# A change to a kernel

A Trainium2 kernel in raw Bass. Each change is traced through the code before it is run; then its result is given, and at the end why.

## The inputs

The reference program's inputs, by name, type and shape:

~~~text
L0_attn_inputs: float32 [1, 2048, 128]
L0_attn_Wq: float32 [128, 128]
L0_attn_bq: float32 [128]
L0_attn_Wk: float32 [128, 128]
L0_attn_bk: float32 [128]
L0_attn_Wv: float32 [128, 128]
L0_attn_bv: float32 [128]
L0_attn_Wo: float32 [128, 128]
L0_attn_bo: float32 [128]
L0_ffn_in_proj_w: float32 [384, 128]
L0_ffn_in_proj_b: float32 [384]
L0_ffn_out_proj_w: float32 [128, 128]
L0_ffn_out_proj_b: float32 [128]
L0_ffn_gate_w: float32 [8, 128]
L0_ffn_gate_b: float32 [8]
L0_ffn_expert_w: float32 [8, 128, 128]
L0_ffn_expert_b: float32 [8, 128]
L0_ffn_ln1_w: float32 [128]
L0_ffn_ln1_b: float32 [128]
L0_ffn_ln2_w: float32 [128]
L0_ffn_ln2_b: float32 [128]
L1_attn_norm_w: float32 [128]
L1_attn_in_proj_w: float32 [772, 128]
L1_attn_conv_w: float32 [512, 4]
L1_attn_conv_b: float32 [512]
L1_attn_dt_bias: float32 [4]
L1_attn_A_log: float32 [4]
L1_attn_D: float32 [4]
L1_attn_ssm_norm_w: float32 [256]
L1_attn_out_proj_w: float32 [128, 256]
L1_attn_post_norm_w: float32 [128]
L1_attn_gate_w: float32 [344, 128]
L1_attn_up_w: float32 [344, 128]
L1_attn_down_w: float32 [128, 344]
L1_ffn_gate_w: float32 [16, 128]
L1_ffn_expert_bias: float32 [16]
L1_ffn_w_gate: float32 [16, 128, 128]
L1_ffn_w_up: float32 [16, 128, 128]
L1_ffn_w_down: float32 [16, 128, 128]
L1_ffn_shared_gate_w: float32 [128, 128]
L1_ffn_shared_up_w: float32 [128, 128]
L1_ffn_shared_down_w: float32 [128, 128]
~~~

## The kernel

This version passes the check below. Parts that the changes do not touch are left out, as marked.

~~~python
from contextlib import ExitStack
import numpy as np
import concourse.bass as bass
from concourse import mybir
F32 = mybir.dt.float32
BF16 = mybir.dt.bfloat16
ALU = mybir.AluOpType
ACT = mybir.ActivationFunctionType
AX_X = mybir.AxisListType.X
P = 128
S = 2048
E = 128
NT = S // P
NB = S // 512
H = 16
D = E // H
SCALE = float(D) ** -0.5
HG = 4
NG = H // HG
NEG = -1.0e30
PAIRS = [(a, b) for a in range(3) for b in range(3)]
SCORE_ROWS = len(PAIRS) * D
OP_ROWS = 96
SHIFT_ROW = OP_ROWS - 3
NE = 8
# ... lines 26 to 62 left out
for _name, _n in (("ident", P), ("mask_qk", P), ("mask_kq", P), ("upto", P), ("after", P), ("ones", P),
# ... lines 64 to 67 left out
class Core:
    def __init__(self, nc):
        self.nc, self.sems = nc, []
    def sem(self, name):
        self.sems.append(self.nc.alloc_semaphore(name=name))
        return self.sems[-1]
# ... lines 74 to 77 left out
    def sb(self, ctx, name, shape, dt=F32):
        return ctx.enter_context(self.nc.sbuf_tensor(name, shape, dt))
# ... lines 80 to 95 left out
def load_stage(g, aps):
# ... lines 97 to 99 left out
    g.parts_dram = nc.dram_tensor("qk_parts", (2, 3, P, S), BF16, kind="Internal").ap()
    with nc.Block() as block:
        @block.sync
        def _(sp):
            sp.dma_start(g.X[:], aps["x"].rearrange("(t p) e -> p t e", p=P)).then_inc(loaded, 16)
            sp.dma_start(g.K[:], aps["consts"]).then_inc(loaded, 16)
            sp.dma_start(g.C[:], aps["cols"]).then_inc(loaded, 16)
            sp.dma_start(g.R[:], aps["rows"].partition_broadcast(P)).then_inc(loaded, 16)
            sp.dma_start(g.W[:], aps["weights"]).then_inc(loaded, 16)
            sp.wait_ge(loaded, 80)
        @block.gpsimd
        def _(pool):
            pool.memset(g.half[:], -0.5).then_inc(const_ready, 1)
# ... lines 113 to 118 left out
def project_stage(g, pre, wq, wk, wv, bq, bk, bv, rope):
    nc = g.nc
    with ExitStack() as ctx:
        XT = g.sb(ctx, pre + "XT", [P, S])
        XR = g.sb(ctx, pre + "XR", [P, NT, E]) if rope else None
        XRT = g.sb(ctx, pre + "XRT", [P, S]) if rope else XT
        SN = g.sb(ctx, pre + "SN", [P, NT, E]) if rope else None
        CS = g.sb(ctx, pre + "CS", [P, NT, E]) if rope else None
        QKF = g.sb(ctx, pre + "QKF", [P, 2, S])
        parts = g.sb(ctx, pre + "parts", [P, 2, 3, S], BF16)
# ... lines 129 to 135 left out
        v_ps, v_sb = g.sem(pre + "v_ps"), g.sem(pre + "v_sb")
        sent = g.sem(pre + "parts_sent")
        with nc.Block() as block:
            @block.sync
            def _(sp):
                if rope:
                    sp.dma_start(CS[:], g.aps["rope_cos"].rearrange("(t p) e -> p t e", p=P)).then_inc(trig, 16)
                    sp.dma_start(SN[:], g.aps["rope_sin"].rearrange("(t p) e -> p t e", p=P)).then_inc(trig, 16)
                for w in range(2):
                    for c in range(3):
                        if c < 2:
                            sp.wait_ge(high, 2 * w + c + 1)
                        else:
                            sp.wait_ge(rest, 2 * w + 2)
                        sp.dma_start(g.parts_dram[w, c], parts[:, w, c, :]).then_inc(sent, 16)
                sp.wait_ge(sent, 6 * 16)
            @block.tensor
            def _(pe):
                for t in range(NT):
                    pe.transpose(ps[:, t // 4, P * (t % 4):P * (t % 4) + P], g.X[:, t, :],
                                 g.k("ident")).then_inc(xt_ps, 1)
                if rope:
                    pe.wait_ge(roped, 3)
                    for t in range(NT):
                        pe.transpose(ps[:, 4 + t // 4, P * (t % 4):P * (t % 4) + P], XR[:, t, :],
                                     g.k("ident")).then_inc(xrt_ps, 1)
                    pe.wait_ge(xrt_sb, NB)
                pe.wait_ge(xt_sb, NB)
                for w, wt in ((0, wq), (1, wk)):
                    for b in range(NB):
                        pe.matmul(ps[:, 4 * w + b, :], g.w(wt), XRT[:, 512 * b:512 * b + 512],
                                  start=True, stop=True).then_inc(qk_ps, 1)
                pe.wait_ge(qk_sb, 1)
                for t in range(NT):
                    pe.matmul(ps[:, t // 4, P * (t % 4):P * (t % 4) + P], XT[:, P * t:P * t + P],
                              g.w(wv), start=True, stop=True).then_inc(v_ps, 1)
            @block.scalar
            def _(act):
                for b in range(NB):
                    act.wait_ge(xt_ps, 4 * b + 4)
                    nc.scalar.copy(XT[:, 512 * b:512 * b + 512], ps[:, b, :]).then_inc(xt_sb, 1)
                if rope:
                    for b in range(NB):
                        act.wait_ge(xrt_ps, 4 * b + 4)
                        nc.scalar.copy(XRT[:, 512 * b:512 * b + 512], ps[:, 4 + b, :]).then_inc(xrt_sb, 1)
                for w, bias in ((0, bq), (1, bk)):
                    act.wait_ge(qk_ps, NB * (w + 1))
                    nc.scalar.activation(QKF[:, w, :], ps[:, 4 * w:4 * w + 4, :], ACT.Identity,
                                         bias=g.c(bias)).then_inc(qk_sb, 1)
                for w in range(2):
                    act.wait_ge(qk_sb, w + 1)
                    nc.scalar.copy(parts[:, w, 0, :], QKF[:, w, :]).then_inc(high, 1)
                    act.wait_ge(rest, 2 * w + 1)
                    nc.scalar.copy(parts[:, w, 1, :], QKF[:, w, :]).then_inc(high, 1)
            @block.vector
            def _(dve):
                if rope:
                    dve.wait_ge(trig, 32)
                    pair = g.X[:].rearrange("p t (i two) -> p (t i) two", two=2)
                    sw = XR[:].rearrange("p t (i two) -> p (t i) two", two=2)
                    sn = SN[:].rearrange("p t (i two) -> p (t i) two", two=2)
                    dve.tensor_tensor(sw[:, :, 0:1], pair[:, :, 1:2], sn[:, :, 0:1], ALU.mult)
                    dve.tensor_tensor(sw[:, :, 1:2], pair[:, :, 0:1], sn[:, :, 1:2],
                                      ALU.mult).then_inc(roped, 1)
                    dve.tensor_tensor(CS[:], g.X[:], CS[:], ALU.mult).then_inc(roped, 1)
                    dve.wait_ge(roped, 2)
                    dve.tensor_tensor(XR[:], XR[:], CS[:], ALU.add).then_inc(roped, 1)
                for w in range(2):
                    dve.wait_ge(high, 2 * w + 1)
                    dve.tensor_tensor(QKF[:, w, :], QKF[:, w, :], parts[:, w, 0, :],
                                      ALU.subtract).then_inc(rest, 1)
                    dve.wait_ge(high, 2 * w + 2)
                    dve.tensor_tensor(parts[:, w, 2, :], QKF[:, w, :], parts[:, w, 1, :],
                                      ALU.subtract).then_inc(rest, 1)
                dve.wait_ge(v_ps, NT)
                dve.tensor_tensor(g.V[:], ps[:, 0:4, :].rearrange("p b (q e) -> p (b q) e", e=E),
                                  over_tiles(g.r(bv)), ALU.add).then_inc(v_sb, 1)
def attention_stage(g, pre, causal):
    nc = g.nc
    UNITS = 2 * NB
# ... lines 216 to 222 stand in the diff
        return 4 * (u % NB) + x // HG + 1 if causal else NT
# ... lines 224 to 240 stand in the diff
        QA = [g.sb(ctx, f"{pre}QA{i}", [OP_ROWS, HG, S], BF16) for i in range(2)]
        KA = [g.sb(ctx, f"{pre}KA{i}", [OP_ROWS, HG, S], BF16) for i in range(2)]
        VA = [g.sb(ctx, f"{pre}VA{i}", [P, NT, HG, 32]) for i in range(2)]
# ... lines 244 to 257 stand in the diff
        q_scores, q_read = g.sem(pre + "query_scores"), g.sem(pre + "query_scores_read")
        folded, split = g.sem(pre + "maxima_folded"), g.sem(pre + "maxima_split")
        part_step = g.sem(pre + "part_step")
        m_in = [g.sem(f"{pre}max_rows_in{i}") for i in range(2)]
        k_scores = g.sem(pre + "key_scores")
        exp_done = g.sem(pre + "exp_done")
        pv_done = g.sem(pre + "pv_done")
        ot_done = g.sem(pre + "ot_done")
        NLOAD = 2 * 3
        ROWS_UNIT = 16 * 3
        def rows_sent(it, u):
            return 16 + ROWS_UNIT * (it * (UNITS // 2) + u // 2 + 1)
        def op_loads(sp, par, group):
            by_group = g.parts_dram.rearrange("w c (n d j) t -> n w c d (j t)", n=NG, j=HG)
            parts = by_group[bass.ds(group, 1)].rearrange("o w c d x -> (o w) c d x")
            for a in range(3):
                rows = slice(3 * D * a, 3 * D * a + 3 * D)
                sp.dma_start(QA[par][rows, :, :].rearrange("r j t -> r (j t)"),
                             parts[0, a].unsqueeze(0).to_broadcast([3, D, HG * S])).then_inc(ld[par], 16)
                sp.dma_start(KA[par][rows, :, :].rearrange("r j t -> r (j t)"), parts[1]).then_inc(ld[par], 16)
        with nc.Block() as block:
# ... lines 279 to 295 stand in the diff
                    pool.tensor_copy(VA[par][:, :, :, 0:D], one).then_inc(v_ready, 1)
                copy_v(0, 0)
                copy_v(1, 1)
                with pool.Fori(0, TURNS) as it:
                    pool.wait_ge(pv_done, it * STEPS + STEPS // 2 + 2)
                    pool.sem_inc(copies_started, 1)
                    copy_v(0, 2 - 2 * it)
                    pool.wait_ge(pv_done, it * STEPS + STEPS + 2)
                    pool.sem_inc(copies_started, 1)
                    copy_v(1, 3 - 2 * it)
            @block.sync
# ... lines 307 to 317 stand in the diff
                    sp.wait_ge(split, it * UNITS + u + 1)
# ... lines 319 to 339 stand in the diff
                    par, q, j = (u // NB) % 2, x // HG, x % HG
                    qt = 4 * (u % NB) + q
                    if u % NB == 0 and x == 0 and c0 == 0:
                        pe.wait_ge(ld[par], 16 * NLOAD * (it + 1 + u // UNITS))
                    a, b = chunks(u, x)[c0]
                    if k >= 2:
                        pe.wait_ge(q_read, it * SLOTS_TURN + k - 1)
                    for c in range(a, b, 4):
                        e = min(b, c + 4)
                        diag = causal and e == qt + 1
                        mm = pe.matmul(ps1[:, k % 2, P * (c - a):P * (e - a)],
                                       QA[par][0:SHIFT_ROW, j, P * qt:P * qt + P],
                                       KA[par][0:SHIFT_ROW, j, P * c:P * e], start=True, stop=not diag)
                        if diag:
                            mm = pe.matmul(ps1[:, k % 2, P * (e - 1 - a):P * (e - a)], g.identb[:],
                                           g.mask_qk[:], start=False, stop=True)
                    mm.then_inc(q_scores, 1)
                def turn(it, k, u):
                    pe.wait_ge(q_read, it * SLOTS_TURN + k - 1)
                    pe.wait_ge(folded, it * UNITS + u + 1)
                    for q in range(4):
# ... lines 361 to 378 stand in the diff
                    if n < RING:
                        pe.wait_ge(exp_done, it * EXPS + RING)
                    else:
                        pe.wait_ge(exp_done, it * EXPS + n + 1)
                    lo = max(0, P * (s - 4 * i)) if causal else 0
                    diag = causal and s >= 4 * i
                    mm = pe.matmul(ps2[:, n % RING, lo:512], KA[par][:, j, P * s:P * s + P],
                                   QA[par][:, j, 512 * i + lo:512 * i + 512], start=True, stop=not diag)
                    if diag:
                        mm = pe.matmul(ps2[:, n % RING, lo:lo + P], g.identb[:], g.mask_kq[:],
                                       start=False, stop=True)
                    mm.then_inc(k_scores, 1)
                def sum_step(it, u, s, st):
                    par, i = (u // NB) % 2, u % NB
                    pe.wait_ge(exp_done, it * EXPS + RING + HG * (st + 1))
                    if s == 0:
                        pe.wait_ge(ot_done, it * UNITS + u + 1)
                        if i == 0:
                            pe.wait_ge(v_ready, it * 2 + par + 1)
                    lo = max(0, P * (s - 4 * i)) if causal else 0
                    for j in range(HG):
                        mm = pe.matmul(psO[32 * j:32 * j + 32, lo:512], VA[par][:, s, j, :],
                                       probs[:, st % 2, j, lo:512], start=(s == 0),
# ... lines 402 to 425 stand in the diff
                            st += 1
                    sum_step(it, *last)
            @block.scalar
            def _(act):
                def copy_out(it, u, st):
                    act.wait_ge(pv_done, it * STEPS + st + 2)
                    group = 2 * it + u // NB
                    dst = g.OT[:, bass.ds(group, 1), 512 * (u % NB):512 * (u % NB) + 512]
                    nc.scalar.copy(dst.rearrange("p o t -> p (o t)"), psO[:]).then_inc(ot_done, 1)
                act.nop().then_inc(exp_done, RING)
                act.nop().then_inc(ot_done, 1)
                with act.Fori(0, TURNS) as it:
                    st = 0
                    for u in range(UNITS):
                        for s in range(key_tiles(u)):
                            lo = max(0, P * (s - 4 * (u % NB))) if causal else 0
                            act.wait_ge(pv_done, it * STEPS + st + 1)
                            for j in range(HG):
                                n = HG * st + j
                                act.wait_ge(k_scores, it * EXPS + n + 1)
                                nc.scalar.activation(probs[:, st % 2, j, lo:512], ps2[:, n % RING, lo:512],
                                                     ACT.Exp, scale=SCALE).then_inc(exp_done, 1)
                            if s == 0 and u:
                                copy_out(it, u - 1, st)
                            st += 1
                    copy_out(it, UNITS - 1, st)
            @block.vector
            def _(dve):
                def fold(it, k, u):
                    dve.wait_ge(q_read, it * SLOTS_TURN + k)
                    if len(chunks(u, 0)) == 2:
                        ins = dve.tensor_reduce(neg_max[:, u % 2, :], part_max[:, u % 2, :, :], AX_X,
                                                ALU.max, negate=True)
                    else:
                        ins = dve.tensor_scalar(neg_max[:, u % 2, :], part_max[:, u % 2, :, 0], -1.0, None,
                                                ALU.mult)
                    ins.then_inc(folded, 1)
                def parts(it, k, u):
                    dve.wait_ge(q_scores, it * SLOTS_TURN + k + 1)
                    dve.wait_ge(m_in[u % 2], rows_sent(it, u) - ROWS_UNIT)
                    row = ps1[0:HG, k % 2, 0:512]
                    dve.tensor_copy(mrow[:, u % 2, 0, :], row).then_inc(part_step, 1)
                    dve.wait_ge(part_step, 2 * (it * UNITS + u) + 1)
                    dve.tensor_tensor(mrest[:], row, mrow[:, u % 2, 0, :], ALU.subtract).then_inc(q_read, 1)
                    dve.wait_ge(q_read, it * SLOTS_TURN + k + 1)
                    dve.tensor_copy(mrow[:, u % 2, 1, :], mrest[:]).then_inc(part_step, 1)
                    dve.wait_ge(part_step, 2 * (it * UNITS + u) + 2)
                    dve.tensor_tensor(mrow[:, u % 2, 2, :], mrest[:], mrow[:, u % 2, 1, :],
                                      ALU.subtract).then_inc(split, 1)
                    return k + 1
                def maxima_work(it, k, work):
                    for w in work:
                        if w[0] == "fold":
                            fold(it, k, w[1])
# ... lines 480 to 498 stand in the diff
        A = g.sb(ctx, pre + "A", [P, NT, E])
        AT = g.sb(ctx, pre + "AT", [P, S])
        inv = g.sb(ctx, pre + "inv", [P, NT, H])
        ps = ctx.enter_context(nc.psum_tensor(pre + "out_ps", [P, 8, 512], F32))
        o_ps, inv_done, a_done = g.sem(pre + "o_ps"), g.sem(pre + "inv_done"), g.sem(pre + "a_done")
        at_ps, at_sb = g.sem(pre + "at_ps"), g.sem(pre + "at_sb")
        y_ps, bias_in, y_done = g.sem(pre + "y_ps"), g.sem(pre + "bias_in"), g.sem(pre + "y_done")
        with nc.Block() as block:
            @block.tensor
            def _(pe):
                for t in range(NT):
                    if t >= 8:
                        pe.wait_ge(a_done, (t - 8) // 4 + 1)
                    for n in range(NG):
                        mm = pe.transpose(ps[:, t % 8, P * n:P * n + P], g.OT[:, n, P * t:P * t + P],
                                          g.k("ident"))
                    mm.then_inc(o_ps, 1)
                for t in range(NT):
                    pe.wait_ge(a_done, max(t // 4 + 1, 3 if t < 8 else 4))
                    pe.transpose(ps[:, t // 4, P * (t % 4):P * (t % 4) + P], A[:, t, :],
                                 g.k("ident")).then_inc(at_ps, 1)
                for t in range(NT):
                    pe.wait_ge(at_sb, t // 4 + 1)
                    pe.matmul(ps[:, 4 + t // 4, P * (t % 4):P * (t % 4) + P], AT[:, P * t:P * t + P],
                              g.w(wo), start=True, stop=True).then_inc(y_ps, 1)
            @block.scalar
            def _(act):
                for b in range(NB):
                    act.wait_ge(at_ps, 4 * b + 4)
                    nc.scalar.copy(AT[:, 512 * b:512 * b + 512], ps[:, b, :]).then_inc(at_sb, 1)
            @block.gpsimd
            def _(pool):
                pool.tensor_tensor(g.Y[:], g.X[:], over_tiles(g.r(bo)), ALU.add).then_inc(bias_in, 1)
            @block.vector
            def _(dve):
                for b in range(NB):
                    dve.wait_ge(o_ps, 4 * b + 4)
                    heads = ps[:, 4 * (b % 2):4 * (b % 2) + 4, :].rearrange("p q (h w) -> p (q h) w", w=32)
                    r = inv[:, 4 * b:4 * b + 4, :].rearrange("p q h -> p (q h)")
                    dve.reciprocal(r, heads[:, :, D]).then_inc(inv_done, 1)
                    dve.wait_ge(inv_done, b + 1)
                    dve.tensor_tensor(A[:, 4 * b:4 * b + 4, :].rearrange("p q (h d) -> p (q h) d", d=D),
                                      heads[:, :, 0:D], over_cols(r, D), ALU.mult).then_inc(a_done, 1)
                dve.wait_ge(y_ps, NT)
                dve.wait_ge(bias_in, 1)
                dve.tensor_tensor(g.Y[:], g.Y[:], ps[:, 4:8, :].rearrange("p b (q e) -> p (b q) e", e=E),
                                  ALU.add).then_inc(y_done, 1)
def norm_ops(g, ctx, pre, block, start, start_at, eps, weight=None, bias=None, out=None):
    nc = g.nc
    out = g.X if out is None else out
    sums = g.sb(ctx, pre + "sums", [P, NT])
    sq = g.sb(ctx, pre + "sq", [P, NT, E])
    var = g.sb(ctx, pre + "var", [P, NT])
    mean_done, centred, squared = g.sem(pre + "mean_done"), g.sem(pre + "centred"), g.sem(pre + "squared")
    var_done, rstd_done, normed = g.sem(pre + "var_done"), g.sem(pre + "rstd_done"), g.sem(pre + "normed")
    halves = [(0, NT // 2), (NT // 2, NT)]
    with g.nc.Block() as block:
        @block.vector
        def _(dve):
            for a, b in halves:
                dve.tensor_reduce(sums[:, a:b], g.Y[:, a:b, :], AX_X, ALU.add).then_inc(mean_done, 1)
            for n, (a, b) in enumerate(halves):
                dve.wait_ge(mean_done, n + 1)
                dve.scalar_tensor_tensor(out=g.Y[:, a:b, :], in0=over_cols(sums[:, a:b], E), scalar=-1.0 / E,
                                         in1=g.Y[:, a:b, :], op0=ALU.mult, op1=ALU.add).then_inc(centred, 1)
            for n, (a, b) in enumerate(halves):
                dve.wait_ge(squared, n + 1)
                dve.tensor_reduce(var[:, a:b], sq[:, a:b, :], AX_X, ALU.add).then_inc(var_done, 1)
                dve.wait_ge(var_done, 3 * n + 1)
                dve.tensor_scalar(var[:, a:b], var[:, a:b], 1.0 / E, eps, ALU.mult, ALU.add).then_inc(var_done, 1)
                dve.wait_ge(rstd_done, n + 1)
                dve.tensor_tensor(out[:, a:b, :], g.Y[:, a:b, :], over_cols(var[:, a:b], E),
                                  ALU.mult).then_inc(var_done, 1)
            if weight:
                dve.wait_ge(var_done, 6)
                dve.tensor_tensor(out[:], out[:], over_tiles(g.r(weight)), ALU.mult).then_inc(normed, 1)
                dve.wait_ge(normed, 1)
                dve.tensor_tensor(out[:], out[:], over_tiles(g.r(bias)), ALU.add).then_inc(normed, 1)
        @block.scalar
        def _(act):
            for n, (a, b) in enumerate(halves):
# ... lines 580 to 582 left out
        def _(pool):
            for n, (a, b) in enumerate(halves):
                pool.wait_ge(var_done, 3 * n + 2)
                pool.tensor_tensor(var[:, a:b], var[:, a:b], g.half[:, a:b], ALU.pow).then_inc(rstd_done, 1)
def norm_stage(g, pre, eps=1e-5, weight=None, bias=None, out=None):
    with ExitStack() as ctx:
        norm_ops(g, ctx, pre, None, None, None, eps, weight, bias, out)
def transpose_ops(g, src, ps, done, wait=None):
# ... lines 591 to 593 left out
def experts2_stage(g):
    nc = g.nc
    with ExitStack() as ctx:
        X1T = g.sb(ctx, "e2_X1T", [P, S])
# ... lines 598 to 602 left out
        first = g.sb(ctx, "e2_first", [P, NT])
        comb = g.sb(ctx, "e2_comb", [P, NT, NE])
        combT = g.sb(ctx, "e2_combT", [NE, S])
# ... lines 606 to 613 left out
        with nc.Block() as block:
            @block.sync
            def _(sp):
                sp.dma_start(eb[:], g.aps["expert_b"]).then_inc(eb_in, 16)
            @block.tensor
            def _(pe):
# ... lines 620 to 634 left out
                for t in range(NT):
# ... lines 636 to 641 left out
                    for half in range(2):
                        pe.matmul(ps[:, 2 * (t % 4) + half, :], X1T[:, P * t:P * t + P],
                                  g.w("fe")[:, 512 * half:512 * half + 512],
# ... lines 645 to 656 left out
            def _(dve):
# ... lines 658 to 665 left out
                then(dve.tensor_reduce(best[:], gates[:], AX_X, ALU.max))
                then(dve.tensor_tensor(gates[:], gates[:], over_cols(best[:], NE), ALU.subtract))
                dve.wait_ge(exps, 1)
                then(dve.tensor_reduce(first[:], gates[:], AX_X, ALU.add))
                then(dve.reciprocal(best[:], first[:]))
                then(dve.tensor_tensor(gates[:], gates[:], over_cols(best[:], NE), ALU.mult))
                left_now = gates
                for i in range(2):
                    then(dve.tensor_reduce(best[:], left_now[:], AX_X, ALU.max))
                    then(dve.tensor_tensor(mark[:], left_now[:], over_cols(best[:], NE), ALU.is_equal))
                    then(dve.tensor_tensor(mark[:], mark[:], over_tiles(g.k("rank")), ALU.mult))
                    then(dve.tensor_reduce(first[:], mark[:], AX_X, ALU.max))
                    if i == 0:
                        then(dve.tensor_tensor(pick[:, 0], mark[:], over_cols(first[:], NE), ALU.is_equal))
# ... lines 680 to 682 left out
                then(dve.tensor_tensor(pick[:, 1], mark[:], over_cols(first[:], NE), ALU.is_equal))
# ... lines 684 to 707 left out
def rms_transposed(g, ctx, pre, block_engines, src, width, weights, dstT, ps, eps=1e-6):
# ... lines 709 to 721 left out
    def dve(eng):
        eng.wait_ge(squared, 1)
        eng.tensor_reduce(ss[:], sq[:], AX_X, ALU.add).then_inc(summed, 1)
# ... lines 725 to 730 left out
    def pool(eng):
        eng.wait_ge(summed, 2)
        eng.tensor_tensor(ss[:], ss[:], g.half[:], ALU.pow).then_inc(rstd, 1)
# ... lines 734 to 740 left out
def ssm_in_stage(g, m):
    nc = g.nc
    with ExitStack() as ctx:
        UT = g.sb(ctx, "si_UT", [P, 1, S])
        pad = g.sb(ctx, "si_pad", [P, 2, CONV - 1 + S])
# ... lines 746 to 752 left out
        with nc.Block() as block:
# ... lines 754 to 788 left out
            def _(act):
# ... lines 790 to 794 left out
                for n in range(4):
# ... lines 796 to 798 left out
                    nc.scalar.copy(pad[:, n % 2, CONV - 1:CONV - 1 + S], ps[:, 4 * (n % 2):4 * (n % 2) + 4, :])\
# ... lines 800 to 806 left out
                for k in range(12):
# ... lines 808 to 810 left out
                    dst = m.xtok[:, 4 * b:4 * b + 4, P * n:P * n + P] if n < 2 else m.btok[:, 4 * b:4 * b + 4, :]
                    nc.scalar.copy(dst, src).then_inc(x_sb, 1)
            @block.vector
            def _(dve):
                rdve(dve)
                for n in range(4):
                    dve.wait_ge(moved, n + 1)
                    dve.tensor_scalar(m.xbc[:, n, :], pad[:, n % 2, CONV - 1:CONV - 1 + S],
                                      g.c("mconv", CONV * n + CONV - 1), g.c("mconvb", n),
                                      ALU.mult, ALU.add).then_inc(conv, 1)
                    for k in range(CONV - 1):
                        dve.wait_ge(conv, 4 * n + k + 1)
                        dve.scalar_tensor_tensor(out=m.xbc[:, n, :], in0=pad[:, n % 2, k:k + S],
# ... lines 824 to 830 left out
def ssm_stage(g, m):
    nc = g.nc
    C = NT
    with ExitStack() as ctx:
# ... lines 835 to 856 left out
        with nc.Block() as block:
# ... lines 858 to 867 left out
            def _(pe):
                pe.wait_ge(step, 10)
                for n, name in enumerate(("upto", "after", "ones")):
# ... lines 871 to 873 left out
                def first(c):
# ... lines 875 to 898 left out
                first(0)
                for c in range(C):
                    if c + 1 < C:
                        first(c + 1)
# ... lines 903 to 993 left out
def ssm_out_stage(g, m):
    nc = g.nc
    with ExitStack() as ctx:
        YT = g.sb(ctx, "so_YT", [P, 2, S])
# ... lines 998 to 1022 left out
def mlp_stage(g):
    nc = g.nc
    rows = [min(P, INTER - P * n) for n in range(3)]
    with ExitStack() as ctx:
        NTt = g.sb(ctx, "ml_NT", [P, 1, S])
        hid = g.sb(ctx, "ml_hid", [P, 3, S])
# ... lines 1029 to 1033 left out
        with nc.Block() as block:
            @block.sync
            def _(sp):
                sp.dma_start(g.XW[:], g.aps["experts"]).then_inc(g.experts_in, 16)
                sp.dma_start(g.sel[:], g.aps["select"]).then_inc(g.experts_in, 16)
# ... lines 1039 to 1042 left out
            def _(act):
                ract(act)
                for i, (n, b) in enumerate(steps):
# ... lines 1046 to 1050 left out
            def _(pe):
                rpe(pe)
                pe.wait_ge(t_sb, NB)
                for i, (n, b) in enumerate(steps):
# ... lines 1055 to 1069 left out
            def _(dve):
# ... lines 1071 to 1073 left out
                for i, (n, b) in enumerate(steps):
# ... lines 1075 to 1083 left out
def experts8_stage(g):
# ... lines 1085 to 1087 left out
    with ExitStack() as ctx:
        XT = g.sb(ctx, "e8_XT", [P, S])
        YT = g.sb(ctx, "e8_YT", [P, S])
# ... lines 1091 to 1094 left out
        total = g.sb(ctx, "e8_total", [P, NT])
        rest = g.sb(ctx, "e8_rest", [RE, S])
        cparts = g.sb(ctx, "e8_cparts", [96, S], BF16)
# ... lines 1098 to 1108 left out
        with nc.Block() as block:
# ... lines 1110 to 1172 left out
            def _(dve):
# ... lines 1174 to 1190 left out
                then(dve.tensor_reduce(total[:], score[:], AX_X, ALU.add))
                then(dve.reciprocal(total[:], total[:]))
                then(dve.tensor_scalar(total[:], total[:], ROUTE_SCALE, None, ALU.mult))
                then(dve.tensor_tensor(score[:], score[:], over_cols(total[:], RE), ALU.mult))
# ... lines 1195 to 1226 left out
def layers(nc, aps, out):
    with ExitStack() as ctx:
        g = Core(nc)
        g.aps = aps
# ... lines 1231 to 1239 left out
        g.half = g.sb(ctx, "minus_half", [P, NT])
        load_stage(g, aps)
        def attention(pre, causal, *names):
            with ExitStack() as actx:
                g.V = g.sb(actx, pre + "V", [P, NT, E])
                project_stage(g, pre, *names[:6], rope=causal)
                if STOP == pre + "proj":
                    return
                g.OT = g.sb(actx, pre + "OT", [P, NG, S])
                attention_stage(g, pre, causal)
# ... lines 1250 to 1252 left out
                if not causal:
# ... lines 1254 to 1264 left out
                def _(sp):
                    sp.dma_start(out.rearrange("o (t p) e -> p (o t) e", p=P), (src or g.X)[:]).then_inc(out_sent, 16)
                    sp.wait_ge(out_sent, 16)
        attention("a_", False, "wq", "wk", "wv", "bq", "bk", "bv", "wo", "bo")
        if STOP and STOP.startswith("a_"):
            return finish()
        attention("f_", True, "fq", "fk", "fv", "fbq", "fbk", "fbv", "fo", "fbo")
        if STOP and STOP.startswith("f_"):
            return finish()
        g.recycle()
        with ExitStack() as mctx:
            m = Mamba()
            m.dt = g.sb(mctx, "m_dt", [P, NT, MH])
            m.xbc = g.sb(mctx, "m_xbc", [P, 4, S])
            m.z = g.sb(mctx, "m_z", [P, NT, DI])
            m.xtok = g.sb(mctx, "m_xtok", [P, NT, DI])
            m.btok = g.sb(mctx, "m_btok", [P, NT, NS])
            ssm_in_stage(g, m)
            m.xs = g.sb(mctx, "m_xs", [P, NT, DI])
            ssm_stage(g, m)
            ssm_out_stage(g, m)
            if STOP == "m_":
                return finish(g.Y)
        with ExitStack() as xctx:
            g.XW = g.sb(xctx, "experts_w", [P, X_N])
            g.sel = g.sb(xctx, "select", [96, RE * P])
            g.experts_in = g.sem("experts_in")
            mlp_stage(g)
            norm_stage(g, "m_n")
            if STOP == "n_":
                return finish()
            experts8_stage(g)
            norm_stage(g, "x_n")
        return finish()
def host_layout(inputs):
    f = {k: np.asarray(v) for k, v in inputs.items()}
    a, m, r = "L0_attn_", "L1_attn_", "L1_ffn_"
    fw = f["L0_ffn_in_proj_w"]
    mw = f[m + "in_proj_w"]
    order = np.arange(E).reshape(NG, HG, D).transpose(0, 2, 1).reshape(E)
    down = np.zeros((3 * P, E), np.float32)
    down[:INTER] = f[m + "down_w"].T
    parts = {
        "wq": f[a + "Wq"][:, order], "wk": f[a + "Wk"][:, order], "wv": f[a + "Wv"], "wo": f[a + "Wo"],
        "fq": fw[0:E][order].T, "fk": fw[E:2 * E][order].T, "fv": fw[2 * E:].T, "fo": f["L0_ffn_out_proj_w"].T,
        "fg": f["L0_ffn_gate_w"].T, "fe": f["L0_ffn_expert_w"].transpose(2, 0, 1).reshape(E, NE * E),
        "mxbc": mw[DI:2 * DI + 2 * NS].T, "mzdt": np.concatenate([mw[0:DI], mw[2 * DI + 2 * NS:]]).T,
        "mo": f[m + "out_proj_w"].T.reshape(2, P, E).transpose(1, 0, 2).reshape(P, 2 * E),
        "mg": f[m + "gate_w"].T, "mu": f[m + "up_w"].T,
        "md": down.reshape(3, P, E).transpose(1, 0, 2).reshape(P, 3 * E), "rg": f[r + "gate_w"].T,
    }
    weights = np.ascontiguousarray(np.concatenate([parts[n] for n in W_COLS], axis=1))
    fb = f["L0_ffn_in_proj_b"]
    cols = {
        "bq": f[a + "bq"][order, None], "bk": f[a + "bk"][order, None], "fbq": fb[0:E][order, None],
        "fbk": fb[E:2 * E][order, None], "mnorm": f[m + "norm_w"][:, None],
        "mconv": f[m + "conv_w"].reshape(4, P, CONV).transpose(1, 0, 2).reshape(P, 4 * CONV),
        "mconvb": f[m + "conv_b"].reshape(4, P).T, "mssm": f[m + "ssm_norm_w"].reshape(2, P).T,
        "mpost": f[m + "post_norm_w"][:, None],
    }
    rows = {
        "bv": f[a + "bv"], "bo": f[a + "bo"], "fbv": fb[2 * E:], "fbo": f["L0_ffn_out_proj_b"],
        "ln1w": f["L0_ffn_ln1_w"], "ln1b": f["L0_ffn_ln1_b"], "ln2w": f["L0_ffn_ln2_w"],
        "ln2b": f["L0_ffn_ln2_b"], "fgb": f["L0_ffn_gate_b"], "dtb": f[m + "dt_bias"],
        "alog": f[m + "A_log"], "dskip": f[m + "D"], "ebias": f[r + "expert_bias"],
    }
    stack = lambda e, s, order: np.concatenate([f[r + e], f[r + s][None]]).transpose(order).reshape(P, -1)
    experts = {
        "gate": stack("w_gate", "shared_gate_w", (2, 0, 1)), "up": stack("w_up", "shared_up_w", (2, 0, 1)),
        "down": stack("w_down", "shared_down_w", (2, 0, 1)),
    }
    i = np.arange(P)
    consts = {
        "ident": np.eye(P), "mask_qk": np.where(i[None, :] > i[:, None], NEG, 0.0),
        "mask_kq": np.where(i[:, None] > i[None, :], NEG, 0.0),
        "upto": i[:, None] <= i[None, :], "after": i[:, None] > i[None, :], "ones": np.ones((P, P)),
        "rank": np.tile(np.arange(NE, 0, -1), (P, 1)),
    }
    inv = (1.0 / 10000.0 ** (np.arange(0, D, 2, dtype=np.float32) / D)).astype(np.float32)
    angle = (np.arange(S, dtype=np.float32)[:, None] * inv[None, :]).astype(np.float32).astype(np.float64)
# ... lines 1345 to 1350 stand in the diff
        "weights": weights, "cols": np.concatenate([cols[n] for n in C_COLS], axis=1),
        "rows": np.concatenate([rows[n] for n in R_COLS]),
        "experts": np.ascontiguousarray(np.concatenate([experts[n] for n in X_COLS], axis=1)),
# ... lines 1354 to 1359 stand in the diff
    import concourse.bacc as bacc
    from concourse.bass_utils import run_bass_kernel_spmd
    nc = bacc.Bacc("TRN2", target_bir_lowering=False, num_devices=1)
    arrays = {f"in_{n}": a for n, a in host_layout(inputs).items()}
    aps = {n[3:]: nc.dram_tensor(n, a.shape, mybir.dt.from_np(a.dtype), kind="ExternalInput").ap()
           for n, a in arrays.items()}
    out = nc.dram_tensor("out", (1, S, E), F32, kind="ExternalOutput").ap()
    layers(nc, aps, out)
    result = run_bass_kernel_spmd(nc, [arrays], core_ids=[0])
    return result.results[0]["out"]
~~~

## The check

Each version is built for the chip and then run in the instruction-level simulator with its race detector on. The run must end, and the outputs must be finite and agree with the reference within bounds. A version can fail by a data race, a semaphore race, a deadlock, NaN or inf, wrong values, a read of memory that it has not written, or a refusal by the build. The simulator fills memory that was never written with NaN and refuses most reads of bytes that still belong to an earlier tile.

## Change 1, to the kernel above

~~~diff
--- before.py
+++ after.py
@@ -216,7 +216,6 @@
     TURNS = NG // 2
     RING = 3
     PRING = 2 * HG
-    AHEAD = 16 if causal else 6
     def key_tiles(u):
         return 4 * (u % NB) + 4 if causal else NT
     def item_tiles(u, x):
@@ -224,17 +223,43 @@
     def chunks(u, x):
         n = item_tiles(u, x)
         return [(a, min(n, a + 8)) for a in range(0, n, 8)]
-    def maxima(first, last):
-        out = [("item", first, x) for x in range(AHEAD if first else 0, 16)] + [("fold", first)]
-        out += [("item", last, x) for x in range(2)] + [("turn", first)]
-        return out + [("item", last, x) for x in range(2, AHEAD)]
-    def slots(work):
-        return sum(len(chunks(w[1], w[2])) if w[0] == "item" else w[0] == "turn" for w in work)
-    before = maxima(0, 1)
-    during = [maxima(u + 1, u + 2) for u in range(UNITS)]
-    SLOTS_BEFORE = slots(before)
-    SLOTS_TURN = sum(slots(w) for w in during)
+    def stream(units):
+        out = []
+        for u in range(units):
+            items = [("item", u, x, c) for x in range(16) for c in range(len(chunks(u, x)))]
+            out += items[:2] + ([("turn", u - 1)] if u else []) + items[2:] + [("fold", u)]
+        return out
+    def cost(w):
+        if w[0] == "item":
+            a, b = chunks(w[1], w[2])[w[3]]
+            return P * (b - a) + 128
+        return 1500 if w[0] == "turn" else 200
+    def uses(work):
+        return sum(w[0] != "fold" for w in work)
     STEPS = sum(key_tiles(u) for u in range(UNITS))
+    FIRST = [sum(key_tiles(v) for v in range(u)) for u in range(UNITS + 1)]
+    SLACK = 2 if causal else 1.5
+    period = len(stream(UNITS + 1)) - len(stream(1))
+    everything = stream(UNITS + 4)
+    def schedule(n_before):
+        work = everything[n_before:n_before + period]
+        total, sofar, halves = sum(cost(w) for w in work), 0, [[] for _ in range(2 * STEPS)]
+        for w in work:
+            at = min(2 * STEPS - 1, 2 * STEPS * sofar // total)
+            sofar += cost(w)
+            halves[at].append(w)
+            if w[0] == "turn" and w[1] <= UNITS and at / 2 > FIRST[w[1]] - SLACK:
+                return None
+        return halves
+    turn0 = everything.index(("turn", 0)) + 1
+    n_before = next(n for n in range(turn0, len(everything)) if schedule(n))
+    before, halves = everything[:n_before], schedule(n_before)
+    loop_work = [w for half in halves for w in half]
+    sent_before = [w[1] for w in before if w[0] == "turn"]
+    sent_early = [w[1] for n, half in enumerate(halves) for w in half if w[0] == "turn" and n < STEPS - 2]
+    sent_late = [w[1] for n, half in enumerate(halves) for w in half if w[0] == "turn" and n >= STEPS - 2]
+    N_SENT = len(sent_before) + TURNS * (len(sent_early) + len(sent_late))
+    SLOTS_BEFORE, SLOTS_TURN = uses(before), uses(loop_work)
     EXPS = HG * STEPS
     assert SLOTS_TURN % 2 == 0 and STEPS % 2 == 0
     with ExitStack() as ctx:
@@ -244,14 +269,13 @@
         probs = g.sb(ctx, pre + "probs", [P, 2, HG, 512])
         part_max = g.sb(ctx, pre + "part_max", [P, 2, 16, 2])
         neg_max = g.sb(ctx, pre + "neg_max", [P, 2, 16])
-        ones = g.sb(ctx, pre + "ones", [3, S], BF16)
         mrest = g.sb(ctx, pre + "mrest", [HG, 512])
         mrow = g.sb(ctx, pre + "mrow", [HG, 2, 3, 512], BF16)
         ps1 = ctx.enter_context(nc.psum_tensor(pre + "ps1", [P, 2, 1024], F32))
         ps2 = ctx.enter_context(nc.psum_tensor(pre + "ps2", [P, RING, 512], F32))
         psO = ctx.enter_context(nc.psum_tensor(pre + "psO", [P, 512], F32))
         cleared = g.sem(pre + "pads_cleared")
-        ones_in = g.sem(pre + "ones_in")
+        pads_in = [g.sem(f"{pre}pads_in{i}") for i in range(2)]
         ld = [g.sem(f"{pre}operands_in{i}") for i in range(2)]
         v_ready = g.sem(pre + "v_copied")
         loads_started, copies_started = g.sem(pre + "loads_started"), g.sem(pre + "copies_started")
@@ -279,17 +303,11 @@
             @block.gpsimd
             def _(pool):
                 for i in range(2):
-                    pool.memset(QA[i][64:OP_ROWS, :, :], 0.0).then_inc(cleared, 1)
-                    pool.memset(KA[i][64:OP_ROWS, :, :], 0.0).then_inc(cleared, 1)
-                pool.wait_ge(cleared, 4)
-                pool.memset(ones[:], 1.0).then_inc(cleared, 1)
-                pool.wait_ge(cleared, 5)
-                for i in range(2):
                     pool.memset(VA[i][:], 0.0).then_inc(cleared, 1)
-                pool.wait_ge(cleared, 7)
+                pool.wait_ge(cleared, 2)
                 for i in range(2):
                     pool.memset(VA[i][:, :, :, D:D + 1], 1.0).then_inc(cleared, 1)
-                pool.wait_ge(cleared, 9)
+                pool.wait_ge(cleared, 4)
                 def copy_v(par, group):
                     src = g.V[:].rearrange("p t (n w) -> p n t w", n=NG)
                     one = src[:, bass.ds(group, 1)].rearrange("p o t (j d) -> p (o t) j d", j=HG)
@@ -307,11 +325,14 @@
             def _(sp):
                 for i in range(2):
                     sp.nop().then_inc(m_in[i], 16)
-                sp.wait_ge(cleared, 5)
-                for i in range(2):
-                    for j in range(HG):
-                        sp.dma_start(KA[i][SHIFT_ROW:OP_ROWS, j, :], ones[:]).then_inc(ones_in, 16)
+                def pads(i):
+                    for dst, w in ((QA, 0), (KA, 1)):
+                        sp.dma_start(dst[i][SCORE_ROWS:OP_ROWS, :, :].rearrange("r j t -> r (j t)"),
+                                     g.aps["pads"][w].bitcast(BF16)).then_inc(pads_in[i], 16)
+                pads(0)
                 op_loads(sp, 0, 0)
+                sp.wait_ge(ld[0], 16 * NLOAD)
+                pads(1)
                 op_loads(sp, 1, 1)
                 def send_rows(it, u):
                     par, i = (u // NB) % 2, u % NB
@@ -319,21 +340,22 @@
                     for c in range(3):
                         dst = QA[par][SHIFT_ROW + c:SHIFT_ROW + c + 1, :, 512 * i:512 * i + 512]
                         sp.dma_start(dst, mrow[:, u % 2, c, :]).then_inc(m_in[u % 2], 16)
-                send_rows(0, 0)
+                for u in sent_before:
+                    send_rows(0, u)
                 with sp.Fori(0, TURNS) as it:
-                    for u in range(UNITS):
-                        if u == NB:
-                            sp.wait_ge(pv_done, it * STEPS + STEPS // 2 + 2)
-                            sp.sem_inc(loads_started, 1)
-                            op_loads(sp, 0, 2 - 2 * it)
-                        send_rows(it, u + 1)
+                    for u in sent_early:
+                        send_rows(it, u)
+                    sp.wait_ge(pv_done, it * STEPS + STEPS // 2 + 2)
+                    sp.sem_inc(loads_started, 1)
+                    op_loads(sp, 0, 2 - 2 * it)
+                    for u in sent_late:
+                        send_rows(it, u)
                     sp.wait_ge(pv_done, it * STEPS + STEPS + 2)
                     sp.sem_inc(loads_started, 1)
                     op_loads(sp, 1, 3 - 2 * it)
                 for i in range(2):
                     sp.wait_ge(ld[i], 16 * NLOAD * (TURNS + 1))
-                    sp.wait_ge(m_in[i], rows_sent(TURNS, 0) - ROWS_UNIT * i)
-                sp.wait_ge(ones_in, 16 * 2 * HG)
+                    sp.wait_ge(m_in[i], 16 + ROWS_UNIT * ((N_SENT + 1 - i) // 2))
             @block.tensor
             def _(pe):
                 def item(it, k, u, x, c0):
@@ -361,18 +383,11 @@
                         mm = pe.transpose(ps1[0:HG, k % 2, P * q:P * q + P],
                                           neg_max[:, u % 2, HG * q:HG * q + HG], g.k("ident"))
                     mm.then_inc(q_scores, 1)
-                def uses(work):
-                    out = []
-                    for w in work:
-                        if w[0] == "item":
-                            out += [(item, w[1], w[2], c) for c in range(len(chunks(w[1], w[2])))]
-                        elif w[0] == "turn":
-                            out.append((turn, w[1]))
-                    return out
-                def maxima_work(it, k, some):
-                    for use, *what in some:
-                        use(it, k, *what)
-                        k += 1
+                def maxima_work(it, k, work):
+                    for kind, *what in work:
+                        if kind != "fold":
+                            (item if kind == "item" else turn)(it, k, *what)
+                            k += 1
                     return k
                 def key_scores(it, u, s, j, n):
                     par, i = (u // NB) % 2, u % NB
@@ -402,24 +417,23 @@
                                        stop=(s == key_tiles(u) - 1))
                     mm.then_inc(pv_done, 1)
                 pe.nop().then_inc(pv_done, 2)
-                pe.wait_ge(cleared, 9)
-                pe.wait_ge(ones_in, 16 * 2 * HG)
-                maxima_work(0, 0, uses(before))
+                pe.wait_ge(cleared, 4)
+                pe.wait_ge(pads_in[0], 32)
+                maxima_work(0, 0, before)
+                pe.wait_ge(pads_in[1], 32)
                 with pe.Fori(0, TURNS) as it:
                     st, k = 0, SLOTS_BEFORE
                     last = None
                     for u in range(UNITS):
-                        n, work = key_tiles(u), uses(during[u])
-                        share = lambda i: work[len(work) * i // (2 * n):len(work) * (i + 1) // (2 * n)]
-                        for s in range(n):
+                        for s in range(key_tiles(u)):
                             if s == 0:
                                 pe.wait_ge(m_in[u % 2], rows_sent(it, u))
                             key_scores(it, u, s, 0, HG * st)
                             key_scores(it, u, s, 1, HG * st + 1)
-                            k = maxima_work(it, k, share(2 * s))
+                            k = maxima_work(it, k, halves[2 * st])
                             key_scores(it, u, s, 2, HG * st + 2)
                             key_scores(it, u, s, 3, HG * st + 3)
-                            k = maxima_work(it, k, share(2 * s + 1))
+                            k = maxima_work(it, k, halves[2 * st + 1])
                             if last:
                                 sum_step(it, *last)
                             last = (u, s, st)
@@ -480,19 +494,16 @@
                         elif w[0] == "turn":
                             k = parts(it, k, w[1])
                         else:
-                            u, x = w[1], w[2]
-                            for c, (a, b) in enumerate(chunks(u, x)):
-                                dve.wait_ge(q_scores, it * SLOTS_TURN + k + 1)
-                                dve.tensor_reduce(part_max[:, u % 2, x, c:c + 1],
-                                                  ps1[:, k % 2, 0:P * (b - a)], AX_X, ALU.max)\
-                                   .then_inc(q_read, 1)
-                                k += 1
+                            u, x, c = w[1:]
+                            a, b = chunks(u, x)[c]
+                            dve.wait_ge(q_scores, it * SLOTS_TURN + k + 1)
+                            dve.tensor_reduce(part_max[:, u % 2, x, c:c + 1], ps1[:, k % 2, 0:P * (b - a)],
+                                              AX_X, ALU.max).then_inc(q_read, 1)
+                            k += 1
                     return k
                 maxima_work(0, 0, before)
                 with dve.Fori(0, TURNS) as it:
-                    k = SLOTS_BEFORE
-                    for u in range(UNITS):
-                        k = maxima_work(it, k, during[u])
+                    maxima_work(it, SLOTS_BEFORE, loop_work)
 def attention_out_stage(g, pre, wo, bo):
     nc = g.nc
     with ExitStack() as ctx:
@@ -1345,6 +1356,8 @@
     cos = np.repeat(np.tile(np.cos(angle), (1, H)), 2, axis=1)
     sin = np.repeat(np.tile(np.sin(angle), (1, H)), 2, axis=1)
     sin[:, 0::2] *= -1.0
+    pads = np.zeros((2, OP_ROWS - SCORE_ROWS, HG * S), np.uint16)
+    pads[1, -3:] = 0x3F80
     c32 = lambda x: np.ascontiguousarray(x, dtype=np.float32)
     return {
         "x": np.ascontiguousarray(f[a + "inputs"].reshape(S, E)),
@@ -1354,6 +1367,7 @@
         "expert_b": f["L0_ffn_expert_b"],
         "consts": c32(np.concatenate([consts[n] for n in K_COLS], axis=1)),
         "rope_cos": c32(cos), "rope_sin": c32(sin),
+        "pads": pads,
         "select": np.repeat(np.tile(np.eye(32, RE), (3, 1)), P, axis=1).astype(np.float32),
     }
 def kernel(**inputs):
~~~

### Trace

1. Hunks in order.
 - AHEAD goes.
 - `maxima`/`during` become `stream`, `schedule`, `halves`, `before`, `loop_work`, `sent_*`, `N_SENT`.
 - SBUF tile `ones` and sem `ones_in` become `pads_in[0..1]`.
 - Pool loses the QA/KA memsets; `cleared` now counts 4.
 - SP gains `pads(i)`, an extra wait on `ld[0]`, and split sends; the loop's load of parity 0 moves.
 - PE takes work per half step; waits are `cleared` 4, `pads_in[0]`, `pads_in[1]`.
 - DVE handles one chunk per entry.
 - Host adds `pads`.

2. Constants. H=16, D=8, HG=4, NG=4, TURNS=2, UNITS=8, SCORE_ROWS=72, OP_ROWS=96, SHIFT_ROW=93. Non-causal: NT=16, two chunks per item, 32 items a unit, STEPS=128, 256 halves. Causal: STEPS=2*(4+8+12+16)=80. Row x of unit i has 4i+x//4+1 tiles; units 0 and 1 have at most 8 tiles and one chunk, units 2 and 3 have two. Items per unit: 16,16,32,32.

3. Period. `stream(9)` minus `stream(1)` is 8 units with 8 turns and 8 folds. Non-causal: 8*34=272 entries, uses 8*33=264, even. Causal: 2*96+8+8=208 entries, uses 200, even. `k % 2` parity is thus kept per turn, and the assert holds. The entry at position p+period is the same kind with u+8; all addressing uses u mod 8 or u%2, so the second turn matches.

4. Does `stream(UNITS+4)` reach far enough? `everything` holds 12 units; n_before+period must stay inside. Turn 0 stands at index 33+2=35 non-causal, so n_before is 36 or more; the slice needs about 308 of 12*34-1=407 entries. Causal: index 17+2=19, n_before≥20; length 288+12+11=311. Room holds unless n_before exceeds 103 causal. Its value needs estimating.

5. Non-causal n_before. Condition: turn u (1..8) has at/2 ≤ 16u−1.5, that is at ≤ 32u−3. Each unit costs 32*1152+1700=38564, and 8 units fill 256 halves, so 32 per unit. With n_before=36 the slice starts after turn 0; turn 1 starts one unit minus 1500 later, sofar=37064, at=256*37064/308512=30. This exceeds 29, so None. One item more removes 1152: 35912 gives 29.8→29, passing. Turn u adds 32 each: 61 ≤ 61, up to turn 8: 253 ≤ 253. So n_before=37. Turn 8 is in the slice, and turn 0 plus early items of unit 1 precede.

6. Causal n_before. FIRST = 0,4,12,24,40,44,52,64,80; SLACK=2, so at ≤ 2*FIRST−4: turn1 ≤4, turn2 ≤20, turn3 ≤44, turn4 ≤76, turn5 ≤84, turn6 ≤100, turn7 ≤124, turn8 ≤156. Costs by unit: u0 tiles 4*(1+2+3+4)=40, 5120+16*128=7168; u1 tiles 104, 13312+2048=15360; u2 168, 21504+4096=25600; u3 232, 29696+4096=33792. Four units sum 81920, plus 4*1700=88720; the total is 177440 over 160 halves, 1109 each. Turn positions measured from turn 0's end: turn1 follows u0's rest, fold, and two u1 items. Two u0 items cost 512; rest 6656+200, plus two u1 items (5 tiles, 768 each) 1536: 8392. Turn2: start 8392+1500, rest of u1 13824+200, plus two u2 items. Row x=0 of u2 has 9 tiles, two chunks: 1152+256=1408; so 25324. Turn3: +1500+24192+200+ first two u3 chunks (13 tiles: 1152+768=1920)=53136. Turn4: +1500+31872+200+512=87220. Turn5: 8392+88720=97112. Turn8: 175940.

7. Limits in cost: at ≤ L means cost < 1109*(L+1). Turn1 <5545, so about 2850 must be advanced. Turn2 <23289, 2035. Turn3 <49905, 3231. Turn4 <85393, 1827. Turn5 <94265, 2847. Turn8 <174113, 1827. The excess is about 3232. After turn 0 the remaining u0 items are x=2,3 (256 each), x=4–7 (384 each), x=8–11 (512 each): 512+1536=2048, three of 512 → 3584. So about 9 more items, n_before≈29. Turn 1 is not in `before`. The range of step 4 is ample. The total over a whole period is invariant, so the slice is cyclic.

8. `next(n ... if schedule(n))`: it returns a nonempty list or None; at n=turn0 both cases return None and the search continues. Turns with w[1] ≤ 8 only are checked; can turn 9 appear in the slice? The slice holds one period, turns 1..8. `sent_before`=[0].

9. Early/late split. Non-causal turns: at 29,61,...,253 for u=1..8; n<126 is early: turns 1,2,3 (29,61,93), and turn 4 at 125 <126 early. Late: 5..8. Causal STEPS−2=78: turn4 at advanced 87220−3584=83636/1109=75, early. Turn 5: 93528/1109=84, late. So four and four. Early sends do u=1..4, then SP waits pv_done `it*STEPS+STEPS//2+2`, reloads parity 0, then sends 5..8.

10. Does send of unit 4 (parity 1, KA/QA[1]) before the reload matter? QA[1] was loaded at start for group 1 and, in later turns, at the end of the previous turn by `op_loads(sp, 1, 3-2*it)`. The shift rows 93–95 are disjoint from the loads' rows 0–71. Unit 4's previous readers of QA[1] shift rows, columns of i=0, are the key-score matmuls of the prior turn's unit 4, done before that turn's end; SP passed `pv_done STEPS+2`. Good. Does DVE's `split` come after? `sp.wait_ge(split, it*UNITS+u+1)` covers it.

11. Send of unit 8 (par 0, i=0) in the loop: QA[0] shift rows columns 0–511. Earlier readers are unit 0's key scores in this turn; SP has passed pv_done half, i.e. all units 0–3 summed. Sends of 1..3 in turn 1: the readers are turn 0's units 1–3, long done. Early send 1 in turn 0: first write. What of the first shift-row data: `pads(0)` writes QA rows 72–95 including 93–95, zero; then send_rows(0,0) overwrites rows 93–95. Is that write ordered after pads on QA? SP never waits on `pads_in`, yet `send_rows` waits on `split`≥1, which follows PE `pe.wait_ge(pads_in[0],32)` through the maxima: PE → q_scores → DVE → folded → turn → split. Ordered transitively for parity 0.

12. For parity 1: the first send is unit 4, in loop; PE waits `pads_in[1]` 32 before the loop; split 5 comes from turn 4 in the loop, so ordered. Sends in `before` are only unit 0. Do items of `before` touch QA[1]? Only units 0 and 1, parity 0. Fine.

13. pads with op_loads: rows 72–96 against 0–71, disjoint. pads shape: destination [24, HG*S=8192] bf16; source `pads[w]` uint16 [24, 8192] bitcast BF16, same dtype. `pads[1,-3:]=0x3F80` is bf16 1.0 in KA rows 93–95; the item matmul reads 0:SHIFT_ROW in both, so excludes shift rows. Rows 72–92 are zero in both. key_scores reads all 96 rows. HWDGE needs no cast here. `from_np(uint16)` presumably exists as a two-byte type; the mapping itself is not printed. Descriptors: 24 rows, 16 KiB each, well under 65,535.

14. `pads_in[i]` collects two DMAs, each 16, and PE waits the full 32; no intermediate wait. The Trainium skill says an in-between value proves nothing, and none is used. At the end, SP no longer waits `ones_in`, but PE waited both.

15. `sp.wait_ge(ld[0], 96)`: NLOAD=6, 16*6=96; op_loads(0) issues six. No dependency on PE, so no deadlock. Memory ordering of `parts_dram`: the previous block waited `sent`.

16. QA/KA fresh space may still carry project-stage buffers (such as parts): the Block boundary closes. With the memsets removed, do DMA writes on SP follow earlier accesses? Block end separates them as it did the former `op_loads`.

17. Removed wait: SP formerly waited `cleared` 5. Partition 64–71 overlapped memset and op_loads; the memset and the wait are gone. `pe.wait_ge(cleared,4)` covers VA memsets: 2+2=4, with Pool's own waits 2 and 4.

18. `m_in` wait by parts: `rows_sent(it,u)-ROWS_UNIT` = 16+48*(it*4+u//2). For u=8, it=0: 16+192; units 0,2,4,6 sent gives 16+192. For u=1: 16. Turn 1's u=1: 16+192; units 1,3,5,7 sent. Sends must all be issued: the send of unit 6 precedes the parts of 8. End: N_SENT=1+2*8=17; i=0: 16+48*9, units 0,2,4,6,8 then 2,4,6,8 =9; i=1: 16+48*8. Correct.

19. Is m_in monotone against PE's `m_in ≥ rows_sent(it,u)`? For unit u on the same semaphore, could u+2's DMA increments be in flight while u's wait is pending? parts(u+2) waits `rows_sent(it,u+2)-48`=rows_sent(it,u), so u's rows have landed before u+2's are split. Closed.

20. Deadlock question: PE at step st, s==0 needs m_in for unit u, which requires turn u issued earlier on PE: at ≤ 2*FIRST−3 or −4, before. Turn u=4 at half 125 non-causal is in step 62; SP early waits for split 5 → steps ≤62. Then SP waits pv_done 64+2, meaning 64 sums. sum_step for step 63 runs in step 64's iteration; PE must enter unit 4, s=0 at step 64, needing m_in[0] for turn 4, already sent early. Key scores of unit 4 use QA[1], fine. Then reload parity 0, and turn 5 at 157 → step 78. Fine. PE needs ld[0] next group at unit 8's first item: it occurs after turn 7 plus.. `items[:2]` of unit 8 follow unit 7's fold; far after half 128. ld[0] threshold 96*(it+1+1) is reached by SP's mid load. Good.

21. Item of unit 4 (parity 1), x=0,c=0: waits ld[1] ≥ 96*(it+1). In turn 1, needs the turn 0 end load, whose SP wait is pv_done STEPS+2 =130, i.e. all 128 sums, the last by `sum_step(it,*last)` at the end of turn 0. Good. But parity-1 items in the slice's tail: at turn end `loop_work` goes to unit 9's items (parity 0); fine.

22. Parity-0 reload hazard: SP overwrites QA[0]/KA[0] once units 0–3 are summed; could maxima items of units 0–3 still be unread? Units 0–3 of maxima precede turn 4 entries on PE; those matmuls precede in PE order the sum at half. Matmuls complete in program order. Then unit 8 items wait ld[0]. And parity-1 reload at the end: all maxima of units 4–7 precede.

23. Wait-value in `item`: `k>=2` waits q_read ≥ it*SLOTS_TURN+k−1. DVE increments q_read once per item and once per `parts`; fold none. Uses equals that count. `turn` waits q_read k−1 and folded it*8+u+1; fold u precedes turn u in the stream by two items, so DVE's fold is reached: DVE order items(u), fold u, two items of u+1, turn. DVE fold waits `q_read` k, its own earlier increments. fold for u=8 in `loop_work`, `before` folds: 0 (included, since turn 0 is). Folded total after before=1; turn index it*8+u+1 for u=8 is 9: folds 0..8. In turn 1, u=1: 10. Good.

24. part_max reuse: items of u+2 write part_max[u%2] after fold u on DVE; items of u+1 use the other half. neg_max[u%2] is overwritten by fold u+2 while the PE transpose turn u reads it: DVE's parts(u) waited q_scores after that transpose, and parts(u) precedes fold u+2. WAR ordering holds. The fold reads part_max columns written by the preceding DVE item: it waits q_read k. DVE's WAR by item u+2 after fold u: dozens of instructions and `parts(u)` with its folded wait through PE lie between.

25. mrest reuse: parts(u+1) overwrites mrest, read by parts(u)'s last subtract; DVE in-order, with q_scores waits between; unchanged code, and items separate them.

26. PE waits `split`? PE's turn slot freed by q_read after mrest. The row copy reads ps1 before, completing per part_step. Fine. PSUM: ps1 4 banks, ps2 3, psO 1, total 8.

27. The chunk index c is carried in the fixed `item(it,k,u,x,c0)`: `for kind, *what` gives u,x,c; turn gets u. DVE `fold(it,k,w[1])` fits. The ld wait triggers on x==0, c0==0. Chunk (0,8) in non-causal 1024 columns, two banks. Causal diag when e==qt+1: the last chunk only. Good.

28. Space: `ones` of 4 KiB goes, nothing grows. Host `pads` is an extra input, created through `aps`, under key "pads" matching `g.aps["pads"]`; the prefix `in_` is stripped by n[3:]. 

29. Closures: `uses` in `attention_stage` and the comprehension names: `for u in range(...)`, `n` inside `sent_early` are local. `key_tiles` is defined before `STEPS`. `schedule` uses `period`, defined before. The lambda capture is gone.

30. The last check: q_read race around `folded` for two-engine waits, and semaphore totals: largest q_read 37+528, small.

31. Weighing: the riskiest new access is the pads DMA into rows 93–95 that `send_rows` rewrites; `pe.wait_ge(pads_in[0], 32)` and the split chain close it. Second is the early/late split, closed by turn 4 at half 125 (75 causal) falling below the boundary. No fault stands, apart from unseen builder treatment of uint16 bitcast. The forecast is a pass.

Verdict before the run: it passes the check (chance of passing: 82 in 100).

### Result

The version passed the check.

## Why change 1 passed

A near version failed with a semaphore race:

~~~text
SemaphoreRace: SP (I-255) increments semaphore 116:a_pads_in from 32 to 48 and is not ordered after PE (I-397)'s wait for it >= 32, which can be met by SP (I-246) (incremented it to 16), SP (I-247) (incremented it to 32) and also by SP (I-247) (incremented it to 32) and this update: on hardware the wait may pass after either.
~~~

From that version to this one:

~~~diff
--- before.py
+++ after.py
@@ -276,5 +276,5 @@
         psO = ctx.enter_context(nc.psum_tensor(pre + "psO", [P, 512], F32))
         cleared = g.sem(pre + "pads_cleared")
-        pads_in = g.sem(pre + "pads_in")
+        pads_in = [g.sem(f"{pre}pads_in{i}") for i in range(2)]
         ld = [g.sem(f"{pre}operands_in{i}") for i in range(2)]
         v_ready = g.sem(pre + "v_copied")
@@ -329,5 +329,5 @@
                     for dst, w in ((QA, 0), (KA, 1)):
                         sp.dma_start(dst[i][SCORE_ROWS:OP_ROWS, :, :].rearrange("r j t -> r (j t)"),
-                                     g.aps["pads"][w].bitcast(BF16)).then_inc(pads_in, 16)
+                                     g.aps["pads"][w].bitcast(BF16)).then_inc(pads_in[i], 16)
                 pads(0)
                 op_loads(sp, 0, 0)
@@ -419,7 +419,7 @@
                 pe.nop().then_inc(pv_done, 2)
                 pe.wait_ge(cleared, 4)
-                pe.wait_ge(pads_in, 32)
+                pe.wait_ge(pads_in[0], 32)
                 maxima_work(0, 0, before)
-                pe.wait_ge(pads_in, 64)
+                pe.wait_ge(pads_in[1], 32)
                 with pe.Fori(0, TURNS) as it:
                     st, k = 0, SLOTS_BEFORE
~~~

The easiest place to break was the pad-row count on which PE waits. `pads(0)` issues two DMAs, and `pads(1)` two more after `sp.wait_ge(ld[0], 16 * NLOAD)`. That wait covers the operand loads, not the pads, so `pads(1)` may be issued before PE's first pad wait has passed, or before the first pads have landed.

In the near version all four raised one `pads_in`. Its message names SP's update from 32 to 48, likely the first DMA of `pads(1)`, as unordered after PE's wait for 32 and able to meet it too.

In this version `.then_inc(pads_in[i], 16)` gives each buffer its own count. `pe.wait_ge(pads_in[0], 32)` and `pe.wait_ge(pads_in[1], 32)` each ask for the whole sum of two DMAs, so nothing else can meet them.

The Trainium skill's DMA engines page supports the rule: engines finish independently, so with DMAs sharing a semaphore a later one's early increments can fill the count while an earlier one has not landed. On a chip PE could then read pad rows that are not yet written; that is not run.

The trace in hindsight. Step 14 decided it: full totals on a semaphore per buffer. False, among others, and in the causal schedule unless noted:
- 6: "turn1 follows u0's rest"; it follows u1's rest, at 15432. Turns 2, 3 and 5 stand at 43244, 77328 and 104152.
- 7: "The excess is about 3232", "n_before≈29", "Turn 1 is not in `before`"; the excess is 27423 (turn 3), n_before is 53, and `before` includes turn 1.
- 8, 9, 11, 12: "turns 1..8", "`sent_before`=[0]", "u=1..4", "Early send 1", "only unit 0", "Only units 0 and 1"; sent before are 0 and 1, early 2 to 5, late 6 to 9, and the items of `before` reach unit 2.
- 9: "=75", "=84, late"; halves 52 and 68, both early.
- 18: "N_SENT=1+2*8=17"; 18, nine per semaphore.
- 20: "after turn 7"; unit 8's first item precedes turn 7.
- 21: "unit 9's items"; the tail reaches unit 10.
- 23: "after before=1"; 2.
- 30: "37+528"; non-causal 36+528.
- 31: "(75 causal)"; turn 4 is at half 52.

Step 13 guessed the uint16 mapping; the pass settles that it builds.

To carry over. When a change lets a second group of DMAs be issued when neither a wait on the first group is known to have passed nor the first group is known to have landed, check that each waited semaphore receives only the increments of the group it stands for, and that the wait asks for their full total.
